# A change to a kernel

A Trainium2 kernel in Tile. Each change is traced through the code before it is run; then its result is given, and at the end why.

## The inputs

From the reference program:

~~~python
kernel_name = 'mk_metaformer_d2_conv_nchw256_4e8ece'
~~~

The reference program's inputs, by name, type and shape:

~~~text
x: float32 [2, 256, 64, 64]
L0_conv_w_qk: float32 [512, 256]
L0_conv_qk_g: float32 [512]
L0_conv_qk_b: float32 [512]
L0_conv_qk_m: float32 [512]
L0_conv_qk_v: float32 [512]
L0_conv_w_v: float32 [256, 256]
L0_conv_v_g: float32 [256]
L0_conv_v_b: float32 [256]
L0_conv_v_m: float32 [256]
L0_conv_v_v: float32 [256]
L0_conv_w_pe: float32 [256, 1, 5, 5]
L0_conv_pe_g: float32 [256]
L0_conv_pe_b: float32 [256]
L0_conv_pe_m: float32 [256]
L0_conv_pe_v: float32 [256]
L0_conv_w_proj: float32 [256, 256]
L0_conv_pr_g: float32 [256]
L0_conv_pr_b: float32 [256]
L0_conv_pr_m: float32 [256]
L0_conv_pr_v: float32 [256]
L0_ffn_U_i: float32 [256, 256]
L0_ffn_V_i: float32 [256, 256]
L0_ffn_b_i: float32 [256]
L0_ffn_U_f: float32 [256, 256]
L0_ffn_V_f: float32 [256, 256]
L0_ffn_b_f: float32 [256]
L0_ffn_U_c: float32 [256, 256]
L0_ffn_V_c: float32 [256, 256]
L0_ffn_b_c: float32 [256]
L0_ffn_U_o: float32 [256, 256]
L0_ffn_V_o: float32 [256, 256]
L0_ffn_b_o: float32 [256]
L1_conv_w_hw: float32 [32, 1, 3, 3]
L1_conv_b_hw: float32 [32]
L1_conv_w_w: float32 [32, 1, 1, 11]
L1_conv_b_w: float32 [32]
L1_conv_w_h: float32 [32, 1, 11, 1]
L1_conv_b_h: float32 [32]
L1_conv_ln_g: float32 [32]
L1_conv_ln_b: float32 [32]
L1_conv_in_proj_w: float32 [128, 32]
L1_conv_conv1d_w: float32 [64, 1, 4]
L1_conv_conv1d_b: float32 [64]
L1_conv_x_proj_w: float32 [34, 64]
L1_conv_dt_proj_w: float32 [64, 2]
L1_conv_dt_proj_b: float32 [64]
L1_conv_A_log: float32 [64, 16]
L1_conv_D: float32 [64]
L1_conv_out_proj_w: float32 [32, 64]
L1_ffn_gate_w: float32 [256, 8]
L1_ffn_gate_b: float32 [8]
L1_ffn_W1: float32 [8, 256, 512]
L1_ffn_b1: float32 [8, 512]
L1_ffn_W2: float32 [8, 512, 256]
L1_ffn_b2: float32 [8, 256]
~~~

## The kernel

This version passes the check below. Parts that the changes do not touch are left out, as marked.

~~~python
from contextlib import ExitStack
import numpy as np
import concourse.bass as bass
import concourse.tile as tile
from concourse import mybir
from concourse.bass import ds
from concourse.masks import make_identity
F32 = mybir.dt.float32
BF16 = mybir.dt.bfloat16
I32 = mybir.dt.int32
AF = mybir.ActivationFunctionType
ALU = mybir.AluOpType
AX = mybir.AxisListType
PSUM = bass.MemoryType.PSUM
P = 128
B, C, HH, WW = 2, 256, 64, 64
N = HH * WW
HEADS, HD, AREA = 8, 32, 4
NA = N // AREA
AROWS = HH // AREA
# ... lines 21 to 24 left out
GC, DI, DS, DTR = 32, 64, 16, 2
ML = 1024
E, HID = 8, 512
TB, RB = 512, 256
# ... lines 29 to 37 left out
def window(d, size, lo=0, hi=None):
    hi = size if hi is None else hi
    return max(0, -(lo + d)), min(size, hi - lo - d)
class Shared:
    def __init__(self, tc, ctx, ap):
        nc = tc.nc
        cp = ctx.enter_context(tc.tile_pool(name="shared", bufs=1))
# ... lines 45 to 57 left out
        at = COL[name].start + i
        return self.prm[lo:hi, at : at + 1]
def bn_fold(nc, pool, eps, g, b, m, v, name):
# ... lines 61 to 63 left out
    nc.scalar.activation(s, v, AF.Sqrt, bias=eps)
# ... lines 65 to 67 left out
    nc.vector.tensor_tensor(t, b, t, ALU.subtract)
    return s, t
def area_attention(tc, sh, ap):
    nc, x = tc.nc, sh.x
    NM, NQ, GH = NA // P, NA // 512, HEADS // 2
    AREAS = [(b, a) for b in range(B) for a in range(AREA)]
    FULL, HALVES = slice(0, NA), [slice(512 * h, 512 * h + 512) for h in range(NQ)]
    with ExitStack() as ctx:
        cp = ctx.enter_context(tc.tile_pool(name="a_const", bufs=1))
        p1 = ctx.enter_context(tc.tile_pool(name="a_1", bufs=1))
        p2 = ctx.enter_context(tc.tile_pool(name="a_2", bufs=2))
        p3 = ctx.enter_context(tc.tile_pool(name="a_3", bufs=3))
        ps1 = ctx.enter_context(tc.tile_pool(name="a_psum_1", bufs=3, space=PSUM))
        ps2 = ctx.enter_context(tc.tile_pool(name="a_psum_2", bufs=1, space=PSUM))
        ctx.enter_context(tc.manual_schedule())
        for i, (b, a) in enumerate(AREAS):
            eng = nc.sync if i % 2 == 0 else nc.scalar
            cut = slice(a * NA, (a + 1) * NA)
            eng.dma_start(x[:, :, b, cut], ap["x"][b, :, cut].rearrange("(c p) n -> p c n", p=P))
        w = {}
        for name in ("wq", "wk", "wv", "wpr"):
            src = ap[name].rearrange("(c p) o -> p c o", p=P)
            w[name] = cp.tile(list(src.shape), F32, name=name)
            nc.gpsimd.dma_start(w[name], src)
        ones = cp.tile([P, HD], F32, name="ones")
        nc.gpsimd.memset(ones, 1.0)
        ones_b = cp.tile([P, P], BF16, name="ones_b")
# ... lines 95 to 105 stand in the diff
            latest[0] = op.ins
        def wide():
            return ps1.tile([P, 2, 512], F32, name="ps", tag="ps")
        def bank():
            return ps2.tile([P, 512], F32, name="po", tag="po")
        def temp(name, A):
            if (name, A) not in held:
                if early[0] is not None and A == 0:
                    held[name, A] = early[0].tile([P, NA], F32, name=name)
                else:
                    held[name, A] = p3.tile([P, NA], F32, name=name, tag="tmp")
            return held[name, A]
        def project(wt, c, src, half, out):
            for k in range(2):
                nc.tensor.matmul(
                    out, wt[:, k, c * P : (c + 1) * P], src(k)[:, HALVES[half]], start=k == 0, stop=k == 1
                )
        def area(A):
            b, a = AREAS[A]
            return x[:, :, b, a * NA : (a + 1) * NA]
        def average(src, to, half):
            ps = bank()
            for c in range(2):
                nc.tensor.matmul(ps, sh.mean_w, src[c][:, HALVES[half]], start=c == 0, stop=c == 1)
            nc.scalar.copy(to[:, HALVES[half]], ps)
        def mean(A, half):
            average([area(A)[:, c] for c in range(2)], temp("pm", A), half)
        def centre(A, c, at=FULL):
            if A not in xns:
                xns[A] = p1.tile([P, 2, NA], F32, name="xn")
            mark(nc.vector.tensor_tensor(xns[A][:, c, at], area(A)[:, c, at], temp("pm", A)[:, at], ALU.subtract))
        def square(A, c, at=FULL):
            nc.scalar.activation(temp(f"sq{c}", A)[:, at], xns[A][:, c, at], AF.Square)
        def variance(A, half):
            average([temp(f"sq{c}", A) for c in range(2)], temp("var", A), half)
        def root(A, part, at=FULL):
            n = (at.stop - at.start) // 32
            if part == 0:
                turned = temp("ln_t", A)[:, at]
                mark(nc.vector.transpose(turned, temp("var", A)[:, at]))
# ... lines 146 to 152 stand in the diff
                    temp("ln_r", A)[:, at].rearrange("p (k i) -> p k i", i=32),
                    y.unsqueeze(2).to_broadcast([P, n, 32]),
                ))
        def scale(A, c, at=FULL):
            mark(nc.vector.tensor_tensor(xns[A][:, c, at], xns[A][:, c, at], temp("ln_r", A)[:, at], ALU.mult))
        def columns(t):
            return lambda k: t[:, k]
        def v_half(A, c, half):
            if A not in vhs:
                vhs[A] = p2.tile([P, 2, AROWS + 4, WW], F32, name="vh")
            ps, r0 = bank(), 2 + half * AROWS // NQ
            project(w["wv"], c, columns(xns[A]), half, ps)
            nc.scalar.activation(
                vhs[A][:, c, r0 : r0 + AROWS // NQ].rearrange("p r w -> p (r w)"), ps, AF.Identity,
                scale=s_v[:, c : c + 1], bias=t_v[:, c : c + 1],
            )
            if half == 0 and AREAS[A][1] > 0:
                nc.gpsimd.tensor_copy(vhs[A][:, c, 0:2], vhs[A - 1][:, c, AROWS : AROWS + 2])
                nc.gpsimd.tensor_copy(vhs[A - 1][:, c, AROWS + 2 :], vhs[A][:, c, 2:4])
        def v_tokens(A, c, half):
            blocks = bank().rearrange("p (m d) -> p m d", d=P)
            src = vhs[A][:, c, 2 : 2 + AROWS].rearrange("p r w -> p (r w)")
            if half == 0:
                vts[A, c] = p2.tile([P, NM, P], F32, name="vt")
            for m in range(HM):
                at = (half * HM + m) * P
                nc.tensor.transpose(blocks[:, m], src[:, at : at + P], sh.ident)
            nc.scalar.copy(vts[A, c][:, half * HM : half * HM + HM], blocks)
        def rows_of(wt, G, half, name, s, t, ps):
            A, c = GROUPS[G]
            ps = bank() if ps is None else ps
            project(wt, c, columns(xns[A]), half, ps)
            out = p2.tile([P, 512], F32, name=f"{name}{half}")
            nc.scalar.activation(out, ps, AF.Identity, scale=s[:, c : c + 1], bias=t[:, c : c + 1])
# ... lines 187 to 221 stand in the diff
            nc.tensor.matmul(
                ps, held.pop("parts").rearrange("p h k i -> p (h k i)"), ident_b, start=True, stop=True
            )
            rows = p1.tile([n, P], BF16, name="rows")
            nc.scalar.copy(rows, ps)
            mxs[G, half] = p2.tile([P, 512], BF16, name=f"mx{half}")
            for h in range(GH):
                nc.sync.dma_start(
                    mxs[G, half][HD * h : HD * h + 3].rearrange("k (i n) -> k i n", n=P),
                    rows[3 * HM * h : 3 * HM * (h + 1)],
                )
        def taps(A):
            vh, a = vhs[A], AREAS[A][1]
            for lower in range(2):
                for c in range(2):
                    if not lower:
                        acc = accs[A, c] = p1.tile([P, AROWS, WW], F32, name=f"acc{c}")
                        nc.vector.tensor_scalar(
                            acc, vh[:, c, 2 : 2 + AROWS], w_pe[:, c, 12:13], t_pe[:, c : c + 1], ALU.mult, ALU.add
                        )
                        yield
                    for k in range(25):
                        dy, dx = k // 5 - 2, k % 5 - 2
                        if dy == 0 and dx == 0 or (dy > 0) != lower:
                            continue
                        r0, r1 = window(dy, AROWS, AROWS * a, HH)
                        w0, w1 = window(dx, WW)
                        part = accs[A, c][:, r0:r1, w0:w1]
                        mark(nc.vector.scalar_tensor_tensor(
                            part, vh[:, c, 2 + r0 + dy : 2 + r1 + dy, w0 + dx : w1 + dx],
                            w_pe[:, c, k : k + 1], part, ALU.mult, ALU.add,
                        ))
                        yield
        def add_taps(A, c):
# ... lines 256 to 271 stand in the diff
                at = slice(HD * h, HD * h + 3)
                nc.tensor.matmul(
                    tiles[h // 2][:, h % 2], ones_b[at], mxs[G, n][at],
                    start=True, stop=False, tile_position=(HD * h, 0),
                )
            for h in range(GH):
                nc.tensor.matmul(
                    tiles[h // 2][:, h % 2], k[head(h), m % HM * P : (m % HM + 1) * P], qs[G, n][head(h)],
                    start=False, stop=True, tile_position=(HD * h, 0),
                )
            exs = []
            for i in range(2):
                exs.append(pe.tile([P, 2, 512], F32, name=f"ex{i}{m % 2}", bufs=1 if m % 2 else 3))
                nc.scalar.activation(exs[i], tiles[i], AF.Exp, scale=HD**-0.5)
            return exs
        values_of = [None]
        def on_columns(to, h, lhs, exs, first, last):
            nc.tensor.matmul(
                to[head(h)], lhs, exs[h // 2][:, h % 2], start=first, stop=last, tile_position=(0, HD * h)
            )
        def values(G, n, m, exs):
            A, c = GROUPS[G]
            if m == 0:
                values_of[0] = ps2.tile([P, 512], F32, name="av_o")
            for h in range(GH):
                on_columns(values_of[0], h, vts[A, c][:, m, head(h)], exs, m == 0, m == NM - 1)
            if m == NM - 1:
                if n == 0:
                    ys[A, c] = p3.tile([P, NA], F32, name="y")
                nc.scalar.copy(ys[A, c][:, HALVES[n]], values_of[0])
        def sums(G, n, half, pairs):
            ps = bank()
            for i, exs in enumerate(pairs):
                for h in range(GH):
                    on_columns(ps, h, ones, exs, i == 0, i == len(pairs) - 1)
            if half == 0:
                held["sum"] = p1.tile([P, 512], F32, name="sum")
                nc.scalar.copy(held["sum"], ps)
# ... lines 310 to 316 stand in the diff
            nc.vector.transpose(
                total.rearrange("p (k i) -> p k i", i=32), small.unsqueeze(2).to_broadcast([P, 512 // 32, 32])
            )
            mark(nc.vector.tensor_tensor(y, y, total, ALU.mult))
        with ExitStack() as own:
            early[0] = own.enter_context(tc.tile_pool(name="a_early", bufs=1))
            def fold(name, k):
                cols = sh.prm[:, COL[name]].rearrange("p (f k) -> p f k", k=k)
                return bn_fold(nc, cp, sh.eps5, *(cols[:, f] for f in range(4)), name)
            s_qk, t_qk = fold("qk", 4)
            s_v, t_v = fold("v", 2)
            s_pe, t_pe = fold("pe", 2)
            s_pr, t_pr = fold("pr", 2)
            for half in range(2):
                mean(0, half)
            def norm(at, half):
# ... lines 333 to 336 left out
                variance(0, half)
                yield
                root(0, 0, at)
                yield
                root(0, 1, at)
                for c in range(2):
                    scale(0, c, at)
                yield
            first, second = (norm(at, half) for half, at in enumerate(HALVES))
# ... lines 346 to 350 left out
            for _ in first:
                pass
            query(0, 0, wide()[:, 0])
            key(0, 0, wide()[:, 0])
# ... lines 355 to 361 left out
            for _ in second:
                pass
            v_tokens(0, 0, 0)
            maxima(0, 3)
            key(0, 1, wide()[:, 0])
            nc.scalar.activation(p1.tile([P, 1], F32, name="idle"), sh.eps5, AF.Exp)
            v_half(0, 0, 1)
            maxima(0, 4)
            v_half(0, 1, 1)
            maxima(0, 5)
            query(1, 0)
            maxima(0, 6)
            key(1, 0)
            maxima(0, 7)
            join(0, 0, nc.vector)
            place(0, 0)
            v_tokens(0, 0, 1)
            query(0, 1)
            w_pe = cp.tile([P, 2, 25], F32, name="w_pe")
            for c in range(2):
                every = sh.prm[:, COL["w_pe"]].rearrange("p (c k) -> p c k", c=2)
                nc.vector.tensor_scalar(w_pe[:, c], every[:, c], s_pe[:, c : c + 1], None, ALU.mult)
# ... lines 384 to 395 stand in the diff
                2: [(1, v_half, 1, 0)], 3: [(1, v_half, 0, 1)], 4: [(1, v_half, 1, 1)],
                6: [(-1, output, 1, 1)], 7: [(1, v_tokens, 0, 0)], 8: [(1, v_tokens, 0, 1)],
                10: [(2, mean, 0)], 14: [(2, mean, 1)],
            },
        ]
        LATE_AROUND = [
# ... lines 402 to 425 stand in the diff
        ]
        TAPS_FIRST = [
            [0] * 10 + [1, 2, 3, 2, 3, 2],
            [2, 0, 2, 2, 3, 3, 3, 2, 2, 0, 3, 3, 3, 3, 3, 3],
        ]
        def works(G, t, *tables):
            A, c = GROUPS[G]
            mine, around = tables
            plan = [(f, G + k, a, len(GROUPS)) for k, f, *a in mine.get(t, ())]
            plan += [(f, A + k, a, len(AREAS)) for k, f, *a in around.get(t, ())]
            for f, at, a, end in plan:
                if 0 <= at < end:
                    f(at, *a)
        pending, due, pairs, odd = None, {}, [], None
        at_end = mybir.DependencyInfo(mybir.DependencyClass.Sync, mybir.DependencyReason.DATA)
        conv = iter(())
        for g in range(16 * len(GROUPS)):
            G, t = divmod(g, 16)
            A, c = GROUPS[G]
            n, m = divmod(t, NM)
            new = G == 0
            if t == 0 and c == 0:
                conv = taps(A)
            if g == 16 * len(GROUPS) - 3:
                for co in range(2):
                    to = area(A)[:, co]
                    nc.vector.tensor_scalar(to, to, t_pr[:, co : co + 1], None, ALU.add)
            exs = scores(G, n, m)
            if pending is not None:
                values(*pending)
            works(G, t, SMALL_FIRST if new else SMALL, {})
            mm, before = None, latest[0]
            for k, at in (AHEAD_FIRST if new else AHEAD).get(t, ()):
                if G + k < len(GROUPS):
                    mm = maxima(G + k, at)
            pair = None
            if m % 2:
                pair = (pairs[-1][0], exs[0])
# ... lines 464 to 471 stand in the diff
                next(conv, None)
            works(G, t, FIRST if new else MINE, AROUND[c])
            if g in due:
                sums(*due.pop(g))
            works(G, t, LATE_FIRST if new else LATE, LATE_AROUND_FIRST if new else LATE_AROUND[c])
            pending = G, n, m, exs
            if m % 2:
                odd = exs[1]
                if m % 4 == 3:
                    due[g + 2] = G, n, m // 4, pairs
                    pairs = pairs[-1:]
            else:
                pairs = (pairs if m % 4 else []) + [exs]
        nc.gpsimd.tensor_tensor(pairs[-1][1], pairs[-1][1], odd, ALU.add)
        values(*pending)
        last = len(AREAS) - 1
        acc = accs.pop((last, 1)).rearrange("p r w -> p (r w)")
        for half, at in enumerate(HALVES):
# ... lines 490 to 492 left out
            y = ys[last, 1][:, at]
            nc.vector.tensor_tensor(y, y, acc[:, at], ALU.add)
            outs = [wide()[:, 0] for _ in range(2)]
            for k in range(2):
                for co, ps in enumerate(outs):
                    nc.tensor.matmul(
                        ps, w["wpr"][:, k, co * P : (co + 1) * P], ys[last, k][:, at], start=k == 0, stop=k == 1
                    )
            for co, ps in enumerate(outs):
                to = area(last)[:, co, at]
                nc.vector.scalar_tensor_tensor(to, ps, s_pr[:, co : co + 1], to, ALU.mult, ALU.add)
def root_steps(nc, pool, v, shape, eps, name="ir"):
    a, f, t = (pool.tile(shape, F32, name=f"{name}_{n}") for n in "aft")
# ... lines 506 to 514 left out
    for _ in range(3):
# ... lines 516 to 520 left out
def three_parts(nc, pool, rest, name):
    shape = list(rest.shape)
    parts = pool.tile(shape, BF16, name=name)
    nc.vector.memset(parts, 0.0)
    part = pool.tile(shape, BF16, name=f"{name}_part")
    for i in range(3):
        nc.vector.tensor_copy(part, rest)
        nc.vector.tensor_copy(parts[32 * i : 32 * i + 1], part[32 * i : 32 * i + 1])
        if i < 2:
            nc.vector.tensor_tensor(rest, rest, part, ALU.subtract)
    return parts
def recurrence(tc, sh, ap, mx, chunks):
    nc, x, tok = tc.nc, sh.x, sh.tok
    xn, xrows = mx.xn, mx.xrows
    M, K = B * CH, 4
    AFTER, EARLY = STEPS - 16, 4
    with ExitStack() as ctx:
        cp = ctx.enter_context(tc.tile_pool(name="r_const", bufs=1))
# ... lines 539 to 542 left out
        bias = cp.tile([P, 2, 3], F32, name="bias")
        nc.gpsimd.tensor_copy(bias, sh.prm[:, COL["lb"]].rearrange("p (c g) -> p c g", g=3))
        nc.gpsimd.tensor_scalar(bias[:, :, 0:2], bias[:, :, 0:2], 0.5, None, ALU.mult)
# ... lines 546 to 555 left out
        def turn_step(to, j):
            for c in range(2):
                nc.tensor.transpose(to[:, c * P : c * P + P], by_step[:, c, j], sh.ident)
        def back_step(to, xt):
            for c in range(2):
                nc.tensor.transpose(to[:, c], xt[:, c], sh.ident)
        def normalise(tag, steps, again):
            with ExitStack() as own:
                wp = own.enter_context(tc.tile_pool(name=f"r_norm{tag}", bufs=3))
                pt = own.enter_context(tc.tile_pool(name=f"r_psum_t{tag}", bufs=2, space=PSUM))
                pb = own.enter_context(tc.tile_pool(name=f"r_psum_b{tag}", bufs=2, space=PSUM))
                own.enter_context(tc.manual_schedule())
                def turn(j):
# ... lines 569 to 572 left out
                    turned = pt.tile([P, K, C], F32, name="turned")
                    for k in range(K):
                        turn_step(turned[:, k], j + k)
                    nc.scalar.copy(xr, turned)
                    nc.sync.dma_start(by_rows[:, j : j + K], xr)
                    return xr
                def measure(xr):
# ... lines 580 to 586 left out
                    nc.scalar.activation(inv, mv[:, :, 1], AF.Sqrt, bias=sh.eps5)
                    return xr, mv, inv
                def scale(xr, mv, inv):
# ... lines 590 to 593 left out
                    for k in range(K):
                        xt = wp.tile([P, 2, P], F32, name="xt", bufs=4)
                        eng = nc.gpsimd if k == K - 1 else nc.vector
                        at = xr[:, k].rearrange("p (c m) -> p c m", c=2)
                        eng.tensor_scalar(xt, at, inv[:, k : k + 1], less[:, k : k + 1], ALU.mult, ALU.add)
# ... lines 599 to 601 left out
                ready, last = measure(raw.pop(0)), None
                for g, j in enumerate(steps):
                    if g + 2 < len(steps):
                        raw[g + 2] = turn(steps[g + 2])
                    now, ready = ready, measure(raw.pop(g + 1)) if g + 1 < len(steps) else None
                    back = scale(*now)
                    for _ in range(3):
                        next(factors, None)
                    if last is not None:
# ... lines 611 to 617 left out
        def run(pool, ps, m, xin, h, hc, houts, beside=None, ahead=None):
# ... lines 619 to 629 left out
            for j, out in enumerate(houts):
                out = out() if callable(out) else out
                for c in range(2) if h is not None else ():
# ... lines 633 to 638 left out
                turned = beside.turn(j - 1) if beside is not None and j else None
                if ahead is not None:
# ... lines 641 to 643 left out
                for c in range(2):
                    t = pool.tile([P, 3, m], F32, name=f"t{c}")
                    for g in reversed(GATES):
                        nc.scalar.activation(t[:, g], now[c][:, g, :m], AF.Tanh, bias=bias[:, c, g : g + 1])
                    cell = pool.tile([P, m], F32, name=f"cell{c}")
                    nc.vector.scalar_tensor_tensor(cell, t[:, 0], 1.0, t[:, 2], ALU.add, ALU.mult)
                    if hc is not None:
                        nc.vector.tensor_tensor(cell, cell, hc[:, c], ALU.add)
                    th = pool.tile([P, m], F32, name=f"th{c}")
                    nc.scalar.activation(th, cell, AF.Tanh, scale=0.5)
                    nc.vector.scalar_tensor_tensor(out[:, c], t[:, 1], 1.0, th, ALU.add, ALU.mult)
                    nc.vector.scalar_tensor_tensor(hc_new[:, c], out[:, c], 0.5, cell, ALU.mult, ALU.mult)
                if turned is not None:
                    beside.add(j - 1, turned)
                    beside.tick(j > 56)
                if ahead is not None:
                    ahead.after(j)
                h, hc = out, hc_new
            if beside is not None:
                beside.add(len(houts) - 1, beside.turn(len(houts) - 1))
            return h, hc
        class Ahead:
            def __init__(self, xp, ps):
# ... lines 667 to 670 left out
                self.turned, self.rows, self.xt = [], {}, {}
                self.roots, self.main = iter(()), False
            def bank(self):
                return self.ps.tile([P, 2, C], F32, name="two", tag="two")
            def back(self, j):
# ... lines 676 to 680 left out
                for j0 in range(4 * (j - 1), 4 * j, 2) if 0 < j <= AFTER // 4 else ():
                    two = self.bank()
                    for k in range(2):
                        turn_step(two[:, k], j0 + k)
                    self.turned.append((j0, two))
                if j >= WARM - EARLY:
                    self.turn_back(j - WARM + EARLY)
            def turn_back(self, q):
                two = self.bank().rearrange("p c k -> p (c k)")[:, :C].rearrange("p (c m) -> p c m", c=2)
                back_step(two, self.xt.pop(q))
                self.kept = q, two
            def after(self, j):
# ... lines 693 to 695 left out
                if self.main:
                    if EARLY <= j + 3 < AFTER:
                        self.scale(j + 3)
                    for _ in range(4):
                        next(self.roots, None)
                    return
                for j0, two in self.turned:
# ... lines 703 to 712 left out
                self.turned = []
                if j == 2:
                    self.roots = self.root(0, 8)
                if j == AFTER // 4:
                    self.roots = self.root(8, AFTER)
                    load_tokens()
                for _ in range(3):
                    next(self.roots, None)
                if WARM - EARLY - 1 <= j < WARM:
                    q = j - (WARM - EARLY - 1)
                    if q < EARLY:
                        self.scale(q)
            def scale(self, q):
# ... lines 726 to 730 left out
            def root(self, j0, j1):
# ... lines 732 to 737 left out
        class Beside:
# ... lines 739 to 741 left out
            def turn(self, j):
                turned = self.ps.tile([P, 2, C], F32, name="two", tag="two")[:, 0]
                for c in range(2):
                    nc.tensor.transpose(turned[:, c * P : c * P + P], xs[:, c, j], sh.ident)
                return turned
            def add(self, j, turned):
# ... lines 748 to 750 left out
                nc.vector.scalar_tensor_tensor(tok[:, j], turned, 0.5, tok[:, j], ALU.mult, ALU.add)
                nc.vector.bn_stats(stats, tok[:, j])
                nc.vector.bn_aggr(self.mv[:, j - self.start], stats)
                if j + 1 in self.ends:
                    self.roots.append(self.root(self.start, j + 1, self.mv))
                    self.start = j + 1
            def root(self, j0, j1, mv):
# ... lines 758 to 761 left out
                else:
                    y = self.pool.tile([P, n], F32, name="last")
                    nc.scalar.activation(y, mv[:, :n, 1], AF.Sqrt, bias=sh.eps6)
# ... lines 765 to 768 left out
                nc.vector.tensor_scalar(mx.more[:, part], y, 1.0, None, ALU.add)
                self.norms += [(j0 + i, inv[:, i : i + 1]) for i in range(n)]
                yield
            def norm(self):
                w, inv = self.norms.pop(0)
                nc.scalar.activation(
                    xn[:, :, 1 + w], tok[:, w, P:], AF.Identity, scale=inv, bias=mx.less[:, w : w + 1]
                )
                self.left.append(w)
            def add_norm(self):
                w = self.left.pop(0)
                mx.add_norm(nc.vector, w)
                nc.vector.bn_stats(mx.half[:, w, 0], tok[:, w, :P])
            def step(self):
                if self.roots and next(self.roots[0], self) is self:
                    self.roots.pop(0)
            def tick(self, fast=False):
                if self.left:
                    self.add_norm()
                for _ in range(1 + fast):
# ... lines 789 to 791 left out
            def rest(self):
# ... lines 793 to 798 left out
        if chunks:
# ... lines 800 to 826 left out
            beside.rest()
            for i, t in enumerate((h, hc)):
                nc.vector.tensor_tensor(guess[:, i], guess[:, i], t, ALU.subtract)
# ... lines 830 to 843 left out
        with ExitStack() as own:
# ... lines 845 to 865 left out
            beside.rest()
# ... lines 867 to 869 left out
def states_off(tc, guess, one, flag, ps):
# ... lines 871 to 877 left out
    nc.vector.tensor_reduce(good, off, AX.X, ALU.add)
# ... lines 879 to 884 left out
class Mixers:
    def __init__(self, tc, ctx, sh, ap, half, xrows):
        self.tc, self.sh, self.ap = tc, sh, ap
        nc = tc.nc
        BC, BD = B * GC, B * DI
        cp = ctx.enter_context(tc.tile_pool(name="m_const", bufs=1))
# ... lines 891 to 896 left out
        self.more = cp.tile([P, WW], F32, name="more")
        self.less = cp.tile([P, WW], F32, name="less")
        self.half = half
# ... lines 900 to 915 left out
    def begin(self):
# ... lines 917 to 919 left out
        at = 4 * B * DI
        self.parts = []
        for n in ("w_xdt", "w_dtp"):
            self.parts.append(free[: B * DTR, at : at + B * DI])
            nc.sync.dma_start(self.parts[-1], ap[n])
            at += B * DI
        self.rest = free[:96, at : at + 3 * GC]
        nc.sync.dma_start(self.rest, ap["b_conv"].partition_broadcast(96))
    def prepare(self, tp, both):
# ... lines 929 to 935 left out
        nc.tensor.matmul(both, *self.parts, start=True, stop=True)
        nc.vector.tensor_copy(self.w_dt, both)
        nc.vector.tensor_copy(self.b_conv, three_parts(nc, tp, self.rest, "bc_parts"))
# ... lines 939 to 941 left out
        for b in range(B):
            nc.gpsimd.tensor_copy(
                self.spread[:, :, DI * b : DI * (b + 1)],
                unit[:, DS * b : DS * (b + 1)].unsqueeze(2).to_broadcast([96, DS, DI]),
# ... lines 946 to 952 left out
    def add_norm(self, eng, w):
        part = self.sh.tok[:, w, :P]
        eng.tensor_scalar(part, part, self.more[:, w : w + 1], self.less[:, w : w + 1], ALU.mult, ALU.add)
    def convolutions(self, pool, ps):
        nc, xn, tok = self.tc.nc, self.xn, self.sh.tok
        def bank(name):
            return ps().tile([P, 512], F32, name=name, tag="m")
        def begin(at, n):
            pc = bank("pc").rearrange("p (c w) -> p c w", w=WW)[:, :n]
            bias = self.b_conv[:, at : at + n].unsqueeze(2).to_broadcast([96, n, WW])
            nc.tensor.matmul(pc, self.ones, bias, start=True, stop=False, skip_group_check=True)
            return pc
        def end(at, pc):
            for h in range(0, pc.shape[1], 4):
                got = pool.tile([P, 4, WW], F32, name="got", bufs=2)
                nc.scalar.copy(got, pc[:, h : h + 4])
                to = tok[:, :, P + at + h : P + at + h + 4]
                nc.gpsimd.tensor_tensor(to, to, got.rearrange("p c w -> p w c"), ALU.add)
# ... lines 971 to 974 left out
        def along(at, n, w, taps, lo):
            pc = begin(at, n)
            for c in range(n):
                for k in range(taps):
                    for b in range(B):
                        rows = slice(64 * b, 64 * b + 64)
                        nc.tensor.matmul(
                            pc[rows, c], w[rows, taps * c + k], xn[rows, at + c, lo + k : lo + k + WW],
                            start=False, stop=k == taps - 1, tile_position=(64 * b, 64 * b), skip_group_check=True,
                        )
            return lambda: end(at, pc)
        def turn(at):
            pt = bank("pt").rearrange("p (i m) -> p i m", m=P)
            for c in range(8):
                h, i = divmod(c, 4)
                nc.tensor.matmul(
                    pt[64 * h : 64 * h + 64, i], xn[:, at + c, 1 : 1 + WW], self.sh.ident,
                    start=True, stop=True, tile_position=(0, 64 * h),
                )
            turned = self.turned = pool.tile([P, 4, P], F32, name="turned")
            return lambda: nc.scalar.copy(turned, pt)
        def across(at, w):
            pcs = [begin(at + 4 * h, 4) for h in range(2)]
            for i in range(4):
                for h in range(2):
                    rows = slice(64 * h, 64 * h + 64)
                    nc.tensor.matmul(
                        pcs[h][:, i], self.turned[rows, i], w[rows, i], start=False, stop=True,
                        tile_position=(64 * h, 0), skip_group_check=True,
# ... lines 1004 to 1013 left out
        bands = [at for at, _ in pieces if at is not None]
        ready = [fetch(*bands.pop(0))]
        for at, work in pieces:
            w = ready.pop(0) if at is not None else None
            if not ready and bands:
                ready.append(fetch(*bands.pop(0)))
            rest = work(w)
            yield
            rest()
            yield
    def centre(self, pool, lo, hi, wide):
# ... lines 1025 to 1028 left out
        nc.vector.tensor_reduce(m, halves, AX.X, ALU.add)
        nc.vector.tensor_scalar(m, m, 1.0 / GC, None, ALU.mult)
        yield
        wide.tensor_tensor(halves, halves, m.unsqueeze(3).to_broadcast(all_), ALU.subtract)
        sq = pool.tile(all_, F32, name=f"c_sq{n}")
        if wide is nc.gpsimd:
# ... lines 1035 to 1038 left out
        nc.vector.tensor_reduce(v, sq, AX.X, ALU.add)
        if wide is nc.gpsimd:
            nc.vector.tensor_scalar(v, v, 1.0 / GC, None, ALU.mult)
            *_, v = root_steps(nc, pool, v, few, 1e-5)
        else:
            nc.scalar.activation(v, v, AF.Sqrt, scale=1.0 / GC, bias=self.sh.eps5)
            nc.vector.reciprocal(v, v)
        yield
        wide.tensor_tensor(halves, halves, v.unsqueeze(3).to_broadcast(all_), ALU.mult)
        yield
    def run(self, left, check=None):
        tc, sh, ap, tok = self.tc, self.sh, self.ap, self.sh.tok
        nc, xn = tc.nc, self.xn
        BC, BD, CN = B * GC, B * DI, ML // P
        c_rows = self.c_rows
        with ExitStack() as ctx:
            p1 = ctx.enter_context(tc.tile_pool(name="m_1", bufs=1))
            p2 = ctx.enter_context(tc.tile_pool(name="m_2", bufs=2))
            pt = ctx.enter_context(tc.tile_pool(name="m_t", bufs=1))
# ... lines 1058 to 1060 left out
            conv = self.convolutions(p1, lambda: psum[0])
            def bank(name):
                return psum[0].tile([P, 512], F32, name=name, tag="m")
            def temp(name):
                tag = "wm" if name == "rows" and temps[-1] is pt else name
# ... lines 1066 to 1069 left out
            def before_line(now, before):
                xl = now["xl"] = p2.tile([P, 4 + ML], F32, name="xl")
                if before is None:
# ... lines 1073 to 1076 left out
            def line(now, i):
                now["line"] = []
                for h in range(2):
                    part = bank("part")
                    now["line"].append(part)
                    for c in range(4):
                        at = CN * i + 4 * h + c
                        for half in range(2):
                            for b in range(B):
                                r = slice(64 * b, 64 * b + 64)
                                to = part[GC * b : GC * (b + 1), c * P : (c + 1) * P]
                                lo = 1 + GC * half
                                nc.tensor.matmul(
                                    to.rearrange("p (r h) -> p r h", h=2)[:, :, half],
                                    xn[r, 3 * GC + at, lo : lo + GC], sh.ident[r, r],
                                    start=True, stop=True, tile_position=(64 * b, GC * b),
                                )
            def line_out(now, apart):
                g, b_ = (sh.col(n, 0, 0, BC) for n in ("ln_g", "ln_b"))
                for h, part in enumerate(now.pop("line")):
                    for up in range(2):
                        to = now["xl"][BC * up : BC * (up + 1), 3 + up + 512 * h : 3 + up + 512 * (h + 1)]
                        if apart and up:
                            nc.vector.tensor_scalar(to, part[:BC], g, b_, ALU.mult, ALU.add)
                        else:
                            nc.scalar.activation(to, part[:BC], AF.Identity, scale=g, bias=b_)
            def gate(now, at):
                pz = now["pz", at.start] = bank("pz")
                to = slice(3 + at.start, 3 + at.stop)
                nc.tensor.matmul(pz, self.w_in[:BC, BD : 2 * BD], now["xl"][:BC, to], start=True, stop=True)
            def gate_out(now):
                zs = now["zs"] = p1.tile([P, ML], F32, name="zs")
                each_half(lambda at: nc.scalar.activation(zs[:, at], now.pop(("pz", at.start)), AF.Silu))
            def inner(now, at):
                pu = now["pu", at.start] = bank("pu")
                for k in range(2):
                    to = slice(3 + at.start - 2 * k, 3 + at.stop - 2 * k)
                    nc.tensor.matmul(pu, self.w_u[:, k], now["xl"][:, to], start=k == 0, stop=k == 1)
            def inner_out(now):
                u = now["u"] = p1.tile([P, ML], F32, name="u")
                each_half(
                    lambda at: nc.scalar.activation(u[:, at], now.pop(("pu", at.start)), AF.Silu, bias=sh.col("c1_b"))
                )
            def b_and_c(now, at):
                pbc = now["pbc", at.start] = bank("pbc")
                nc.tensor.matmul(pbc, self.w_bc, now["u"][:, at], start=True, stop=True)
            def b_first(now, copy):
                now["b"], now["bc"] = p2.tile([96, ML], BF16, name="s_b"), temp("rows")
# ... lines 1125 to 1128 left out
            def b_rest(now, at):
                pbc, s = now["pbc", at.start], now["b"]
                nc.vector.tensor_tensor(now["bc"][:96, at], pbc[:96], s[:, at], ALU.subtract)
# ... lines 1132 to 1134 left out
            def b_third(now, eng):
                third = now["b"][64:96]
                eng.tensor_tensor(third, now["bc"][64:96], third, ALU.subtract)
            def step_sizes(now, at):
                pd = now["pd", at.start] = bank("pd")
                nc.tensor.matmul(pd, self.w_dt, now["u"][:, at], start=True, stop=True)
            def absolute(now):
                e, _ = now["e"], now["top"] = temp("e"), temp("top")
                each_half(
                    lambda at: nc.scalar.activation(e[:, at], now["pd", at.start], AF.Abs, bias=sh.col("dt_b"))
                )
            def positive(now, at, apart):
                pd = now.pop(("pd", at.start))
                if apart:
                    nc.vector.tensor_scalar(now["top"][:, at], pd, sh.col("dt_b"), 0.0, ALU.add, ALU.max)
                else:
                    nc.scalar.activation(now["top"][:, at], pd, AF.Relu, bias=sh.col("dt_b"))
            def exponent(now, add=True):
                now["wm"] = temp("wm")
                nc.scalar.activation(now["e"], now["e"], AF.Exp, scale=-1.0)
                if add:
                    nc.scalar.activation(now["wm"], now["e"], AF.Identity, bias=self.unit[:, 0:1])
            def logarithm(now, less=False):
                wm = now["wm"]
                now["delta"] = p2.tile([P, ML], F32, name="delta")
                nc.scalar.activation(now["delta"], wm, AF.Ln)
                if less:
                    nc.scalar.activation(wm, wm, AF.Identity, bias=self.unit[:, 1:2])
            def lost(now, eng):
                eng.tensor_tensor(now["e"], now["e"], now["wm"], ALU.subtract)
            def found(now, eng):
                eng.tensor_tensor(now["delta"], now["delta"], now["e"], ALU.add)
            def whole(now, eng):
                eng.tensor_tensor(now["delta"], now["delta"], now["top"], ALU.add)
            def times_u(now, eng):
                now["du"] = p2.tile([P, ML], F32, name="du")
                eng.tensor_tensor(now["du"], now["delta"], now["u"], ALU.mult)
            parts = [{} for _ in range(N // ML)]
            first = parts[0]
            last = len(parts) - 1
            with ExitStack() as own:
# ... lines 1176 to 1182 left out
                for _ in range(3):
# ... lines 1184 to 1196 left out
                for _ in others:
# ... lines 1198 to 1219 left out
                temps.pop()
            ps = psum[0] = ctx.enter_context(tc.tile_pool(name="m_psum", bufs=2, space=PSUM))
            p3 = ctx.enter_context(tc.tile_pool(name="m_3", bufs=2))
            p4 = ctx.enter_context(tc.tile_pool(name="m_4", bufs=4))
            steps = [(i, n) for i in range(len(parts)) for n in range(DS)]
            checks = iter(()) if check is None else check(ps)
# ... lines 1226 to 1256 left out
            def skip(i):
                parts[i]["y"] = ps.tile([P, ML], F32, name="yp", bufs=1)
# ... lines 1259 to 1264 left out
            def put(i, lo, hi):
                y = parts[i]["zs"]
                po = parts[i]["po"] = bank("po").rearrange("p (c w) -> p c w", w=WW)[:, : hi - lo]
                for c in range(lo, hi):
                    for half in range(2):
                        for b in range(B):
                            r = slice(64 * b, 64 * b + 64)
                            mine = y[r, c * P : (c + 1) * P].rearrange("p (r h) -> p r h", h=2)[:, :, half]
# ... lines 1273 to 1276 left out
            def put_out(i, lo, hi):
                at = P + 3 * GC + CN * i
                to = tok[:, :, at + lo : at + hi].rearrange("p w c -> p c w")
                nc.vector.tensor_tensor(to, to, parts[i].pop("po"), ALU.add)
            def beside(i, n):
                now, new = parts[i], parts[i + 1] if i < last else None
# ... lines 1283 to 1350 left out
def experts(tc, sh, ap, out, half, left):
    nc, tok = tc.nc, sh.tok
    NH, T, K = HID // P, B * N, TB // P
    NBLK = 2 * T // RB + E - 1
    TILES, J = T // P, RB // P
    OFTEN = 2 * T // RB + E // 2
    NB = NBLK + NBLK % 2
    with ExitStack() as ctx:
        cp = ctx.enter_context(tc.tile_pool(name="e_const", bufs=1))
# ... lines 1360 to 1376 left out
        place = cp.tile([P, RB], BF16, name="place")
# ... lines 1378 to 1399 left out
        held = ctx.enter_context(ExitStack())
# ... lines 1401 to 1407 left out
        def normalise(p2, logits, halves):
            with ExitStack() as own:
                ps = own.enter_context(tc.tile_pool(name="e_psum_n", bufs=2, space=PSUM))
                pg = own.enter_context(tc.tile_pool(name="e_psum_g", bufs=1, space=PSUM))
                pn = own.enter_context(tc.tile_pool(name="e_n", bufs=2))
# ... lines 1413 to 1423 left out
                def turn(g):
                    turned = ps.tile([P, 2, K, P], F32, name="turned")
# ... lines 1426 to 1448 left out
                def scale(g):
# ... lines 1450 to 1470 left out
                def take_gates(q, pe):
                    mine = pn.tile([P, TB], F32, name="by_expert_s", bufs=1)
# ... lines 1473 to 1555 left out
        def route():
            with ExitStack() as own:
                p1 = own.enter_context(tc.tile_pool(name="e_r1", bufs=1))
# ... lines 1559 to 1563 left out
                with tc.tile_pool(name="e_n2", bufs=4) as p2:
# ... lines 1565 to 1570 left out
                rest = ps.tile([P, E * TILES], F32, name="rest")
                turned = both.rearrange("p t e -> p e t")
# ... lines 1573 to 1596 left out
                slots = p1.tile([P, TILES, 2], F32, name="slots")
# ... lines 1598 to 1655 left out
        def run_blocks(lo, hi):
            with ExitStack() as own:
                p2 = own.enter_context(tc.tile_pool(name="e_b2", bufs=2))
                p3 = own.enter_context(tc.tile_pool(name="e_b3", bufs=3))
# ... lines 1660 to 1688 left out
                    py = ps.tile([P, J, C], F32, name="py")
# ... lines 1690 to 1746 left out
        def combine():
            with ExitStack() as own:
                p2 = own.enter_context(tc.tile_pool(name="e_c2", bufs=3))
                p4 = own.enter_context(tc.tile_pool(name="e_c4", bufs=5))
                ps = own.enter_context(tc.tile_pool(name="e_psum_c", bufs=3, space=PSUM))
                for g in range(T // TB):
# ... lines 1753 to 1759 left out
                    po = ps.tile([P, 2, P, K], F32, name="po")
# ... lines 1761 to 1770 left out
                    parts = [slice(0, 2)] if g < T // TB - 1 else [slice(0, 1), slice(1, 2)]
# ... lines 1772 to 1784 left out
def body(tc, ap, out):
    with ExitStack() as ctx:
        sh = Shared(tc, ctx, ap)
        area_attention(tc, sh, ap)
        own = ctx.enter_context(tc.tile_pool(name="statistics", bufs=1))
        half = own.tile([P, WW, 2, 6], F32, name="half")
# ... lines 1791 to 1819 left out
    for to in range(HH):
# ... lines 1821 to 1893 left out
~~~

## The check

Each version is built for the chip and then run in the instruction-level simulator with its race detector on. The run must end, and the outputs must be finite and agree with the reference within bounds. A version can fail by a data race, a semaphore race, a deadlock, NaN or inf, wrong values, a read of memory that it has not written, or a refusal by the build. The simulator fills memory that was never written with NaN and refuses most reads of bytes that still belong to an earlier tile. Tile gives a tile its slot at its first write; tiles of one tag take their slots in the order in which the code first writes them, while other ready work may be reordered; a deadlock over slots is found when the kernel is built. The race detector takes semaphore waits and drains, with what follows from them, as order. Queue order serves between TensorE's matmuls and transposes, except in the row-tile case below; on another engine it does not order a compute instruction's write after an earlier compute instruction's read, whatever the distance. It also counts as data races, when nothing orders them, two engines on one PSUM bank and 32-partition quadrant, reads included; two matmuls from different row tiles of one tiling mode into one bank and quadrant; and two Pool instructions in which different Q7 cores both read or both write the same 16 partitions, the cores being counted from each operand's start partition. A wait on an engine's compute instruction covers its earlier compute instructions. Most reads of SBUF or PSUM bytes last written under another tensor's name are refused, padding included.

## Change 1, to the kernel above

~~~diff
--- before.py
+++ after.py
@@ -95,11 +95,11 @@
         nc.gpsimd.memset(ones_b, 1.0)
         ident_b = cp.tile([P, P], BF16, name="ident_b")
         nc.gpsimd.tensor_copy(ident_b, sh.ident)
-        held, xns, vhs, vts, qs, ks, mxs, accs, ys, nms = ({} for _ in range(10))
+        held, xns, vhs, vts, qs, ks, kds, mxs, accs, ys, nms = ({} for _ in range(11))
         GROUPS = [(A, c) for A in range(len(AREAS)) for c in range(2)]
         HM = NM // NQ
         early = [None]
-        minus_half = cp.tile([P, NA // 32], F32, name="minus_half")
+        minus_half = cp.tile([P, 1], F32, name="minus_half")
         nc.gpsimd.memset(minus_half, -0.5)
         latest = [None]
         def mark(op):
@@ -146,7 +146,7 @@
                 t = turned.rearrange("p (k i) -> p k i", i=32)[:, :, 0]
                 y = held["root", at.start] = p1.tile([P, NA // 32], F32, name="root")[:, :n]
                 nc.gpsimd.tensor_scalar(y, t, 1e-6, None, ALU.add)
-                nc.gpsimd.tensor_tensor(y, y, minus_half[:, :n], ALU.pow)
+                nc.gpsimd.tensor_tensor(y, y, minus_half.to_broadcast([P, n]), ALU.pow)
             else:
                 y = held.pop(("root", at.start))
                 mark(nc.vector.transpose(
@@ -187,35 +187,55 @@
             return out
         def query(G, half, ps=None):
             if half == 0:
-                nms[G] = p3.tile([P, NQ, GH, NM], F32, name="nm")
+                nms[G] = p2.tile([P, NQ, GH, NM], F32, name="nm")
             qs[G, half] = rows_of(w["wq"], G, half, "q", s_qk, t_qk, ps)
         def key(G, half, ps=None):
             ks[G, half] = rows_of(w["wk"], G, half, "k", s_qk[:, 2:4], t_qk[:, 2:4], ps)
         def head(h):
             return slice(HD * h, HD * h + HD)
+        def key_difference(G):
+            kds[G] = p1.tile([P, 512], F32, name="kd")
+            nc.gpsimd.tensor_tensor(kds[G], ks[G, 1], ks[G, 0], ALU.subtract)
         CHUNKS = [(i, n) for n in range(NQ) for i in range(HM)]
         CHUNKS += [(i, n) for i in range(HM, NM) for n in range(NQ)]
         def maxima(G, at):
-            i, n = CHUNKS[at]
+            i, n = CHUNKS[at] if G == 0 else divmod(at, 2)
+            keys = ks[G, n] if G == 0 else ks[G, 0] if n else kds[G]
             tiles = [wide(), wide()]
             for h in range(GH):
                 mm = nc.tensor.matmul(
                     tiles[h // 2][:, h % 2], qs[G, i // HM][head(h), i % HM * P : (i % HM + 1) * P],
-                    ks[G, n][head(h)], start=True, stop=True, tile_position=(HD * h, 0),
+                    keys[head(h)], start=True, stop=True, tile_position=(HD * h, 0),
                 )
-            for j in range(2):
-                nc.vector.tensor_reduce(
-                    nms[G][:, n, 2 * j : 2 * j + 2, i], tiles[j], AX.X, ALU.max, negate=True
-                )
+            if G == 0:
+                for j in range(2):
+                    nc.vector.tensor_reduce(
+                        nms[G][:, n, 2 * j : 2 * j + 2, i], tiles[j], AX.X, ALU.max, negate=True
+                    )
+            elif n == 0:
+                held["more"] = [p1.tile([P, 2, 512], F32, name=f"more{j}") for j in range(2)]
+                for j in range(2):
+                    nc.scalar.activation(held["more"][j], tiles[j], AF.Relu)
+            else:
+                for h in range(GH):
+                    more = held["more"][h // 2][:, h % 2]
+                    nc.vector.tensor_tensor_reduce(
+                        more, tiles[h // 2][:, h % 2], more, -1.0, 3.0e38, ALU.add, ALU.min,
+                        accum_out=nms[G][:, 0, h, i : i + 1],
+                    )
             return mm.ins
         def join(G, half, eng=nc.gpsimd):
             nm = nms[G][:, :, :, HM * half : HM * half + HM]
             rest = p1.tile([P, GH, HM], F32, name="rest")
             parts = held["parts"] = p1.tile([P, GH, 3, HM], BF16, name="parts")
-            nc.vector.tensor_tensor(rest, nm[:, 0], nm[:, 1], ALU.min)
+            least = nm[:, 0]
+            if G == 0:
+                nc.vector.tensor_tensor(rest, nm[:, 0], nm[:, 1], ALU.min)
+                least = rest
             for i in range(2):
-                eng.tensor_copy(parts[:, :, i], rest)
-                eng.tensor_tensor(rest if i == 0 else parts[:, :, 2], rest, parts[:, :, i], ALU.subtract)
+                eng.tensor_copy(parts[:, :, i], least)
+                eng.tensor_tensor(rest if i == 0 else parts[:, :, 2], least, parts[:, :, i], ALU.subtract)
+                least = rest
         def place(G, half):
             n = GH * 3 * HM
             ps = bank()[:n, :P]
@@ -256,16 +276,12 @@
             y = ys[A, c]
             mark(nc.vector.tensor_tensor(y, y, accs.pop((A, c)).rearrange("p r w -> p (r w)"), ALU.add))
         def output(A, co, half):
-            ps = bank()
+            ps, to = bank(), area(A)[:, co, HALVES[half]]
             project(w["wpr"], co, lambda k: ys[A, k], half, ps)
-            if half == 0:
-                held["o", co] = p1.tile([P, NA], F32, name="o")
-            nc.scalar.activation(
-                held["o", co][:, HALVES[half]], ps, AF.Identity, scale=s_pr[:, co : co + 1], bias=t_pr[:, co : co + 1]
-            )
-        def residual(A, co):
-            o = held.pop(("o", co))
-            mark(nc.vector.tensor_tensor(area(A)[:, co], area(A)[:, co], o, ALU.add))
+            mark(nc.vector.scalar_tensor_tensor(to, ps, s_pr[:, co : co + 1], to, ALU.mult, ALU.add))
+        def shift(A, co):
+            to = area(A)[:, co]
+            nc.scalar.activation(to, to, AF.Identity, bias=t_pr[:, co : co + 1])
         def scores(G, n, m):
             tiles, k = [wide(), wide()], ks[G, m // HM]
             for h in range(GH):
@@ -310,7 +326,7 @@
                 return
             y, total = ys[GROUPS[G]][:, HALVES[n]], held.pop("sum")
             nc.vector.tensor_tensor(total, total, ps, ALU.add)
-            turned = p1.tile([P, 512], F32, name="turned")
+            turned = pairs[-1][0][:, 0]
             nc.vector.transpose(turned, total)
             small = p1.tile([P, 512 // 32], F32, name="small")
             nc.vector.reciprocal(small, turned.rearrange("p (k i) -> p k i", i=32)[:, :, 0])
@@ -384,12 +400,12 @@
             early[0] = None
         pe = ctx.enter_context(tc.tile_pool(name="a_ex", bufs=1))
         MINE = {0: [(1, query, 1)], 11: [(2, query, 0)], 12: [(2, key, 0)], 15: [(2, key, 1)]}
-        SMALL = {1: [(0, place, 1)], 9: [(1, place, 0)]}
-        LATE = {5: [(1, join, 0)], 13: [(1, join, 1)]}
+        SMALL = {2: [(0, place, 1)], 10: [(1, place, 0)]}
+        LATE = {7: [(1, join, 0)], 15: [(2, key_difference), (1, join, 1)]}
         AROUND = [
             {
-                2: [(0, v_tokens, 1, 0)], 3: [(0, v_tokens, 1, 1)], 4: [(1, variance, 0)],
-                6: [(1, variance, 1)], 7: [(-1, output, 0, 0)], 8: [(-1, output, 0, 1)],
+                1: [(-1, shift, 0)], 2: [(0, v_tokens, 1, 0)], 3: [(0, v_tokens, 1, 1)], 4: [(1, variance, 0)],
+                5: [(-1, shift, 1)], 6: [(1, variance, 1)], 7: [(-1, output, 0, 0)], 8: [(-1, output, 0, 1)],
                 10: [(-1, output, 1, 0)], 14: [(1, v_half, 0, 0)],
             },
             {
@@ -402,24 +418,26 @@
             {
                 0: [(1, centre, 0)], 1: [(1, square, 0)], 2: [(1, centre, 1), (-1, add_taps, 1)],
                 3: [(1, square, 1)], 6: [(1, root, 0)],
-                8: [(1, root, 1), (1, scale, 0)], 9: [(-1, residual, 0)], 10: [(1, scale, 1)],
+                8: [(1, root, 1), (1, scale, 0)], 10: [(1, scale, 1)],
             },
-            {7: [(-1, residual, 1)], 15: [(0, add_taps, 0)]},
+            {15: [(0, add_taps, 0)]},
         ]
         FIRST = {
             0: [(1, key, 1)], 1: [(1, query, 1)], 11: [(2, query, 0)], 12: [(2, key, 0)], 15: [(2, key, 1)],
         }
-        SMALL_FIRST = {5: [(0, place, 1)], 9: [(1, place, 0)]}
-        LATE_FIRST = {3: [(0, join, 1)], 7: [(1, join, 0)], 13: [(1, join, 1)]}
+        SMALL_FIRST = {5: [(0, place, 1)], 10: [(1, place, 0)]}
+        LATE_FIRST = {
+            0: [(1, key_difference)], 3: [(0, join, 1)], 7: [(1, join, 0)], 15: [(2, key_difference), (1, join, 1)],
+        }
         LATE_AROUND_FIRST = {
             1: [(1, centre, 0)], 2: [(1, centre, 1), (1, square, 0)], 3: [(1, square, 1)],
             6: [(1, root, 0)], 8: [(1, root, 1), (1, scale, 0)], 9: [(1, scale, 1)],
         }
-        AHEAD = {t: [(1, t + 2)] if t < 14 else [(2, t - 14)] for t in range(16)}
+        AHEAD = {t: [(1, t)] for t in range(16)}
         order = [(0, 8 + i) for i in range(8)] + [(1, i) for i in range(16)]
         AHEAD_FIRST = dict(AHEAD)
-        for t in range(14):
-            AHEAD_FIRST[t] = [order.pop(0) for _ in range(2 if t < 10 else 1)]
+        for t in range(16):
+            AHEAD_FIRST[t] = [order.pop(0) for _ in range(2 if t < 8 else 1)]
         TAPS = [
             [1, 0, 0, 2, 2, 2, 2, 1, 0, 0, 1, 2, 2, 2, 3, 2],
             [2, 0, 2, 2, 3, 2, 2, 1, 1, 0, 3, 2, 3, 2, 2, 1],
@@ -464,8 +482,9 @@
             elif odd is not None:
                 pair = (pairs[-1][1], odd)
             if pair is not None:
-                add = nc.gpsimd.tensor_tensor(pair[0], *pair, ALU.add)
-                if mm is not None:
+                mine = new or m % 2
+                add = (nc.gpsimd if mine else nc.vector).tensor_tensor(pair[0], *pair, ALU.add)
+                if mm is not None and mine:
                     tc.add_manual_dep(add.ins, mm.name, at_end, reason="beside the reductions")
                     tc.add_manual_dep(add.ins, before.name, at_end, reason="beside the reductions")
             for _ in range((TAPS_FIRST if A == 0 else TAPS)[c][t]):
~~~

### Trace

1. Hunks in order.
 - Setup: adds dict `kds`; `minus_half` shrinks to `[P, 1]`.
 - `root`: `minus_half` is broadcast to `[P, n]`.
 - `query` to `join`: `nms` moves from 3 slots to 2. New tag `kd` (2048 B), new tags `more0`/`more1` (4096 B each). For G > 0, `maxima` uses Relu plus `tensor_tensor_reduce`; `join` reads `nm[:, 0]` directly.
 - `output`: VectorE accumulates into x in place. Tag `o` and `residual` go, `shift` comes.
 - `sums`: `turned` becomes `pairs[-1][0][:, 0]`.
 - Tables: `place`, `join`, `key_difference`, `shift`, `AHEAD` and `AHEAD_FIRST` are retimed.
 - Pair add: runs on VectorE at even m past group 0, without the manual dependencies.

2. Constants: NA = 1024, NM = 8, NQ = 2, HM = 4, GH = 4, 8 areas, 16 groups. `minus_half` is fully memset before any use. With n = 16 or 32, the Pool `pow` has a step-0 second input from SBUF, and y has the same n columns. The values are the old ones.

3. Is the maximum still right? For key j, k0[j] and k1[j] are paired, and max(q·k0, q·k1) = q·k0 + relu(q·(k1−k0)). `kds[G]` is `ks[G,1] - ks[G,0]`. For even `at`, `divmod` gives n = 0 and `keys` parses to `kds[G]`; for odd `at`, it is `ks[G, 0]`. Relu of the first goes to `more`. The second computes (tile + more) × −1.0, then takes the min seeded by 3.0e38, giving the negated maximum. That reads the positional arguments as scale, seed, op0, op1; the Trainium skill does not give the builder's signature. Rounding in the shift multiplies numerator and denominator alike, so it cancels in the softmax.

4. Operands of that reduce: in0 `[P, 512]` in PSUM, in1 SBUF, out SBUF in place at equal addresses, accum `[P, 1]`. Only one tensor input is in PSUM, within the limit the Trainium skill's PSUM page sets for VectorE. Relu reads `[P, 2, 512]` over two banks, the same shape that Exp already reads. All start at partition 0, so no quadrant mismatch exists.

5. Is every `nms` column written before `join`? Group 0: `order` has 8 + 16 = 24 entries, and the pops are 8×2 + 8×1 = 24. t = 0..3 take (0,8)..(0,15); `join(0,1)` at late t = 3 follows them. t = 4..7 take (1,0)..(1,7); `join(1,0)` at late t = 7 needs i = 0..3, written by `at` 1, 3, 5, 7. t = 8..15 take (1,8)..(1,15), then `join(1,1)` at late t = 15. Later groups run (G+1, t) at t, so the same two points hold, the last being group 14 feeding 15. The n = 1 plane is never written for G > 0 and never read, since `least = nm[:, 0]`.

6. Keys and queries: `key(1,1)` is in FIRST t = 0, `key_difference(1)` in LATE_FIRST t = 0, first use t = 4. For G+2, `key` 0 is at t = 12, `key` 1 at t = 15, the difference at late t = 15, and its first matmul at t = 0 of the next group. The single `kd` slot was last read at `at` = 14, t = 14. `qs[G+1,1]` appears at t = 0 (t = 1 in group 0), and i = 4 is needed at t = 8. Key slots: `k0` of group G is last read by scores at t = 11 and replaced at 12; `k1` is last read at t = 15 before its replacement. Out-of-range groups are dropped by `0 <= at < end`.

7. Two `nms` slots: `nms[2]` is first written at g = 17, while `nms[0]` was last read at g = 3. `nms[3]` is first written at g = 33, after `join(1,1)` at g = 15. No cycle.

8. `join` arithmetic for G > 0: i = 0 copies `least`, then writes `rest = least - parts0`; `least = rest`; i = 1 gives parts1, then parts2 = rest − parts1. `rest` is written before being read. In group 0 `least` is `rest` from the start, which is the old form. The `parts` key holds one value at a time: join at 7 and place at 10; join at 15 and place at 2 of the next group. `mxs[G,1]` is needed at t = 8, so 2 is early enough; `mxs[G+1,0]`, placed at 10, is needed at the next t = 0.

9. Can the PSUM tag `ps` deadlock? Three two-bank slots. At each step scores takes two, drained by Exp; maxima takes two, drained by Relu or the reduce. The reduce needs `more`, written by an earlier Relu. A new `more0` waits for the previous reduce, issued earlier. Every wait points backwards in code order. Heads 0 and 1 write different banks of one tile, so within one tile row tiles do not share a bank.

10. Is the scratch `pairs[-1][0][:, 0]` still wanted? At m = 7 the list is [exs4, exs6]; `due[g + 2]` fires at m = 1 of the next half. The m = 7 add wrote exs6[0], the m = 0 add wrote exs6[1], and values of exs6 ran at m = 7. The `sums` matmuls read both tiles, then `total += ps` waits for them, then the transpose overwrites. The m = 1 pair add touches exs8[0] and exs9[0] only. Of the three even slots, exs10 takes exs4's at m = 2 and exs12 takes exs6's at m = 4, both after sums. Shape `[P, 512]` F32 is as before. Lines 490 to 492 are left out; the final half adds exs6[1] before them.

11. Pair adds on VectorE: the operands are the same tiles, both in SBUF and starting at partition 0. Dropping the manual edges removes only timing order; tracked dependencies still order writer and reader. On the retained adds, `mm` and `before` precede `add`, so no loop arises.

12. x in place: `shift(A-1, 0)` at t = 1, outputs for co 0 at 7 and 8; `shift(A-1, 1)` at 5, outputs for co 1 at 10 and at t = 6 of c = 1. Each element gets t_pr once and s_pr·ps once. Areas 0..6 are shifted here, and area 7 by the `tensor_scalar` at g = 253. The centring reads of area A−1 are long past. `add_taps` of c = 1 at t = 2 precedes output at 7. In `scalar_tensor_tensor`, ps is PSUM and `to` SBUF: legal. No `residual` entry remains in the tables.

13. Space: growth is 2048 + 8192 − 4096 (`o`) − 2048 (`turned`) − 256 − 96 = 3744 B. Visible tiles with x: 65536 x; about 1024 ident and mean_w; 9088 constants; 29312 for `a_1`; 49664 for `a_2`; 24576 for `a_3`; 32768 for exponentials; total near 211968 B of the about 212,800 B usable. About 900 B is left for `prm`, eps tiles and folds. `Shared` is left out, so the full total cannot be formed. It is tight, and nothing printed exceeds the limit.

14. Weighing: no ordering, slot or value fault appears. The riskiest new access is the scratch over exs6[0], closed by `nc.vector.tensor_tensor(total, total, ps, ALU.add)` and the m = 1 timing. The remaining doubt is SBUF space (a build refusal), then the reduce's argument meaning. The forecast is a pass.

Verdict before the run: it passes the check (chance of passing: 81 in 100).

### Result

The version passed the check.

## Why change 1 passed

A near version deadlocked:

~~~text
DeadlockException: Deadlock detected!
Tile po_973 (needed by I-974, InstMatmult from kernel.py::305) is waiting for a slot of tag 'po' (without tag= or offset=, a tile's tag is its name) of pool 'a_psum_2' (bufs=1); all of that tag's slots are held by po_968.
Tile k1_971 (needed by I-972, InstActivation from kernel.py::186) is waiting for a slot of tag 'k1' (without tag= or offset=, a tile's tag is its name) of pool 'a_2' (bufs=2); all of that tag's slots are held by k1_263, k1_385.
If the tiles on a line above must be live at the same time, raise bufs= for their tag or give some of them another tag.
  line 1909, in kernel: with tile.TileContext(nc) as tc:
~~~

From that version to this one:

~~~diff
--- before.py
+++ after.py
@@ -400,7 +400,7 @@
             early[0] = None
         pe = ctx.enter_context(tc.tile_pool(name="a_ex", bufs=1))
-        MINE = {0: [(1, query, 1)], 11: [(2, query, 0)], 12: [(2, key, 0)], 13: [(2, key, 1)]}
-        SMALL = {1: [(0, place, 1)], 9: [(1, place, 0)]}
-        LATE = {5: [(1, join, 0)], 13: [(1, join, 1), (2, key_difference)]}
+        MINE = {0: [(1, query, 1)], 11: [(2, query, 0)], 12: [(2, key, 0)], 15: [(2, key, 1)]}
+        SMALL = {2: [(0, place, 1)], 10: [(1, place, 0)]}
+        LATE = {7: [(1, join, 0)], 15: [(2, key_difference), (1, join, 1)]}
         AROUND = [
             {
@@ -424,9 +424,9 @@
         ]
         FIRST = {
-            0: [(1, key, 1)], 1: [(1, query, 1)], 11: [(2, query, 0)], 12: [(2, key, 0)], 13: [(2, key, 1)],
+            0: [(1, key, 1)], 1: [(1, query, 1)], 11: [(2, query, 0)], 12: [(2, key, 0)], 15: [(2, key, 1)],
         }
-        SMALL_FIRST = {5: [(0, place, 1)], 9: [(1, place, 0)]}
+        SMALL_FIRST = {5: [(0, place, 1)], 10: [(1, place, 0)]}
         LATE_FIRST = {
-            0: [(1, key_difference)], 3: [(0, join, 1)], 7: [(1, join, 0)], 13: [(1, join, 1), (2, key_difference)],
+            0: [(1, key_difference)], 3: [(0, join, 1)], 7: [(1, join, 0)], 15: [(2, key_difference), (1, join, 1)],
         }
         LATE_AROUND_FIRST = {
@@ -434,9 +434,9 @@
             6: [(1, root, 0)], 8: [(1, root, 1), (1, scale, 0)], 9: [(1, scale, 1)],
         }
-        AHEAD = {t: [(1, t + 2)] if t < 14 else [(2, t - 14)] for t in range(16)}
+        AHEAD = {t: [(1, t)] for t in range(16)}
         order = [(0, 8 + i) for i in range(8)] + [(1, i) for i in range(16)]
         AHEAD_FIRST = dict(AHEAD)
-        for t in range(14):
-            AHEAD_FIRST[t] = [order.pop(0) for _ in range(2 if t < 10 else 1)]
+        for t in range(16):
+            AHEAD_FIRST[t] = [order.pop(0) for _ in range(2 if t < 8 else 1)]
         TAPS = [
             [1, 0, 0, 2, 2, 2, 2, 1, 0, 0, 1, 2, 2, 2, 3, 2],
~~~

The tightest place is the two-slot tag `k1`. During group G it holds `ks[G, 1]` and `ks[G + 1, 1]`. `scores(G, n, m)` reads `ks[G, m // HM]`, so `ks[G, 1]` is read at t = 4..7 and 12..15. A third key half may therefore be first written only after the t = 15 scores. `15: [(2, key, 1)]` ensures this, because `exs = scores(G, n, m)` precedes `works(G, t, FIRST if new else MINE, AROUND[c])`.

The near version had `13: [(2, key, 1)]`. Its activation `k1_971` waits for a slot while both are held, and the scores matmuls of t = 14 and 15, which would free one, come later in code. The projection's bank, likely `po_968`, waits for that activation. The next bank, `po_973`, likely that of `sums` due at t = 13, waits for `po_968`, so the queue never reaches those scores. The low ids `k1_263` and `k1_385` point to groups 0 and 1, hence `FIRST`.

The early key was needed because `AHEAD` used `(2, t - 14)` from t = 14, which needs the new `kds`. `AHEAD = {t: [(1, t)] for t in range(16)}` removes that need, with joins moved to 7 and 15. The rule is from the message and the code: a slot is freed only when all accesses of its tile are done, so those not yet issued must still be able to issue.

On a chip. No chip run of this version is shown, and a pass in the simulator leaves that open.

The trace in hindsight. The forecast was right. Step 6 decided it: "`k1` is last read at t = 15 before its replacement" is exactly what the near version broke. Step 5 recounts the maxima against the moved joins correctly, and step 9 covers the `ps` slots, not that of `po`. Step 13's growth of 3744 B and its visible total of 211968 B recount correctly; it rested on `Shared` being left out, and the pass settles that space suffices. Step 3 guessed the argument meaning of `tensor_tensor_reduce`; the run agrees with that reading. Step 10 left lines 490 to 492 open, and the simulator run found no fault there.

To carry over. When a change to a hand-ordered Tile schedule moves a producer of a rotating tag, find the last reader of the tile whose slot it takes and check that this reader is issued before the new first write. Also check that the bank feeding that write is not needed by work in between.
